# Gated linear-attention layer with causal convolution and a feed-forward branch

A Trainium2 kernel in raw Bass, and a series of changes to it. Each change is traced through the code, then its result is given.

The kernel walks 16 sequences, each as two halves of 256 tokens, and each half as two chunks of 128. The tensor engine writes feed-forward products into the four `fb` PSUM banks and projections, attention products and state updates into the four banks of `abx`, named `ab[0]` to `ab[3]`. The scalar engine evaluates activations and writes the high parts of split operands. The vector engine writes the low parts, merges the attention levels into `att` and does the normalisations, the Pool engine computes the powers, and the sync queue moves `x`, the output and streamed weights. Each engine runs its own loop, ordered by semaphores; `Signal.at` computes most of their targets from sequence, half and count.

## The inputs

The reference program's inputs, by name, type and shape:

~~~text
L0_attn_hidden_states: float32 [16, 512, 256]
L0_attn_up_w: float32 [512, 256]
L0_attn_gate_w: float32 [512, 256]
L0_attn_conv_w: float32 [512, 4]
L0_attn_conv_b: float32 [512]
L0_attn_q_w: float32 [64, 512]
L0_attn_k_w: float32 [64, 512]
L0_attn_g_w: float32 [64, 512]
L0_attn_g_b: float32 [64]
L0_attn_tau_w: float32 [64, 512]
L0_attn_tau_b: float32 [64]
L0_attn_ig_w1: float32 [16, 512]
L0_attn_ig_w2: float32 [512, 16]
L0_attn_ig_b2: float32 [512]
L0_attn_residual_weight: float32 [512]
L0_attn_norm_weight: float32 [512]
L0_attn_down_w: float32 [256, 512]
L0_ffn_w1_w: float32 [1024, 256]
L0_ffn_w1_s: float32 [1024]
L0_ffn_w2_w: float32 [1024, 256]
L0_ffn_w2_s: float32 [1024]
L0_ffn_h1_w: float32 [1024, 1024]
L0_ffn_h1_s: float32 [1024]
L0_ffn_h2_w: float32 [1024, 1024]
L0_ffn_h2_s: float32 [1024]
L0_ffn_w3_w: float32 [256, 1024]
L0_ffn_w3_s: float32 [256]
~~~

## The kernel

This version passes the check below. Parts that the changes do not touch are left out, as marked.

~~~python
from contextlib import ExitStack
import concourse.bass as bass
import numpy as np
from concourse import mybir
F32 = mybir.dt.float32
F32R = mybir.dt.float32r
ALU = mybir.AluOpType
ACT = mybir.ActivationFunctionType
P = 128
B, T, H = 16, 512, 256
DI, K, R, W = 512, 64, 16, 4
F = 1024
CH = 128
NC = 2
N = CH * NC
HALVES = T // N
HB, DB, FB = H // P, DI // P, F // P
LEVELS = 7
UP = CH // 2
MOVING = 3 * CH // 2
STEP = (32, 8, 2)
EPS = 1e-5
KEPS2 = 1e-24
STAGE = 1024
SLOTS = 8
LOG_DEG = 10
CHUNKS = (["up"] + [f"w1{k}" for k in range(2)] + [f"w2{k}" for k in range(2)] + ["gate", "proj", "comb"]
          + [f"h1{k}" for k in range(8)] + ["down"] + [f"h2{k}" for k in range(8)] + ["w30", "w31"])
Z = 32
ZK = 2 * Z + R + 1
COMB = CHUNKS.index("comb")
SPLIT = {"up": 0, "gate": 1, "proj": 2, "down": 3}
LOADS = [(n, m) for n in ("w1", "h1", "h2") for m in range(FB)] + [("w3", 0), ("w3", 1)]
WHOLE = {n: i for i, n in enumerate(c for c in CHUNKS if c not in SPLIT and c != "comb")}
def log1p_ratio():
    e = (np.cos(np.pi * (np.arange(400) + 0.5) / 400) + 1) / 2
    c = np.polynomial.Chebyshev.fit(e, np.log1p(e) / e, LOG_DEG, domain=[0, 1])
    return [float(x) for x in c.convert(kind=np.polynomial.Polynomial).coef]
class Signal:
    def __init__(self, sem, per_half, primed=0):
        self.sem, self.n, self.primed = sem, per_half, primed
    def at(self, half, k=None):
        seq, place = half
        k = self.n if k is None else k
        return seq * (HALVES * self.n) + (place * self.n + k + self.primed)
class SeqSignal:
    def __init__(self, sem, per_seq):
        self.sem, self.n = sem, per_seq
    def at(self, seq, k=None):
        return seq * self.n + (self.n if k is None else k)
def layer_program(nc, x, stage_w, ig1t, ig2t, convw, convb, projb, resw, normw, s1, s2, sh1, sh2, s3, ident,
                  masks, out):
    ctx = ExitStack()
    with ctx:
        def sb(name, shape, dt=F32):
            return ctx.enter_context(nc.sbuf_tensor(name, shape, dt))
        def sig(name, per_half, primed=0):
            return Signal(ctx.enter_context(nc.semaphore(name)), per_half, primed)
        def seq_sig(name, per_seq):
            return SeqSignal(ctx.enter_context(nc.semaphore(name)), per_seq)
        def sem(name):
            return ctx.enter_context(nc.semaphore(name))
        def at_same_place(name, shape, dt, place):
            return nc.alloc_sbuf_tensor_at(name, shape, dt, offset=place)
        def next_place():
            return -(-nc.sbuf_base // 32) * 32
        def lie_off(blocks):
            gap = (wwhole_place + 64 * blocks - next_place()) % 512
            if gap:
                sb(f"gap{next_place()}", [P, gap // 4])
# ... lines 71 to 135 left out
        mv = sb("mv", [P, NC, 2])
        varp, rstd = sb("varp", [P, NC]), sb("rstd", [P, NC])
        ssk, rkn = sb("ssk", [P, NC]), sb("rkn", [P, NC])
        msq, rms = sb("msq", [P, NC]), sb("rms", [P, NC])
        later_k, earlier_q = sb("later_k", [P, 1]), sb("earlier_q", [P, 1])
        k_sq, nb = sb("k_sq", [P, CH]), sb("nb", [P, 4])
        fb = [ctx.enter_context(nc.psum_tensor(f"fb{i}", [P, 512], F32)) for i in range(4)]
        abx = ctx.enter_context(nc.psum_tensor("ab", [P, 4, 512], F32))
        ab = [abx[:, i, :] for i in range(4)]
        lev_out = [abx[:, 0:2, 0:CH], abx[:, 2:4, CH:CH + MOVING], abx[:, 0:2, CH:CH + MOVING]]
        pair_out = abx[:, 0:2, CH + MOVING:]
        const_in = sem("const_in")
        stage_in = [sem(f"stage_in{i}") for i in range(SLOTS)]
        prep_act, prep_dve, prep_pe, prep_pool = sem("prep_act"), sem("prep_dve"), sem("prep_pe"), sem("prep_pool")
        flag_pe, flag_dve, ig2_d = sem("flag_pe"), sem("flag_dve"), sem("ig2_d")
        block_d = sem("block_d")
        stream_in = [sem(f"stream_in{i}") for i in range(2)]
        x_in = [sem(f"x_in{i}") for i in range(HALVES)]
        x_out = [sem(f"x_out{i}") for i in range(HALVES)]
        up_mm, z_mm, l1_mm, gate_mm = sig("up_mm", 2), sig("z_mm", 1), sig("l1_mm", FB), sig("gate_mm", 2)
# ... lines 156 to 186 left out
        G_ABS = 2 * NC + 1
        G_POLY = G_ABS + LOG_DEG + 2
# ... lines 189 to 193 left out
        CONSTS = [(ig1w, ig1t), (ig2raw, ig2t), (convw_s, convw), (convb_s, convb), (projb_s, projb), (resw_s, resw),
                  (normw_s, normw), (s1_s, s1), (s2_s, s2), (sh1_s, sh1), (sh2_s, sh2), (s3_s, s3), (ident_s, ident),
                  (pair_mask, masks[:, LEVELS - 1, :])]
        def stage_slot(n):
            return (sgate[:].rearrange("p d t -> p (d t)"), shift[:].rearrange("p d t -> p (d t)"),
                    v[:].rearrange("p c d -> p (c d)"), raw[:].rearrange("p a b t -> p (a b t)"), stage_more[:, 0, :], stage_more[:, 1, :],
                    mixed[:], small[:, 0:STAGE])[n % SLOTS]
        def rows(c):
            return slice(c * K, (c + 1) * K)
        kx, qs = t3[rows(1), :], small[rows(0), UP + 4 * CH:UP + 6 * CH].rearrange("p (c t) -> p c t", c=NC)
        def later(ap, m, r):
            return ap.rearrange("p (s t) -> p s t", t=4 * m)[:, :, (r + 1) * m:]
        def streamed(ap, m, r):
            first, n = (0, 3, 5)[r] * CH // 4, (3 - r) * CH // 4
            return ap[..., first:first + n].rearrange("p (s t) -> p s t" if len(ap.shape) == 2 else "p c (s t) -> p c s t", t=(3 - r) * m)
        def rounds(engine):
            return nc.Fori(0, B - 1, engines=[engine.engine], hint_back_edge=True)
        block = ctx.enter_context(nc.Block())
        @block.sync
        def _(sp):
# ... lines 214 to 223 left out
            def load_weights(me, i):
# ... lines 225 to 238 left out
                sp.dma_start(dst, src).then_inc(stream_in[i % 2], 16)
            def half(seq, p, last, exact):
                me = (seq, p)
                if not (last and p == HALVES - 1):
                    if p == 0:
                        sp.wait_ge(x_out[1], seq * 16 + 16)
                        sp.dma_start(xin[:, 1, :, :], x[seq * HALVES + 1]).then_inc(x_in[1], 16)
                    else:
                        sp.wait_ge(x_out[0], seq * 16 + 16)
                        sp.dma_start(xin[:, 0, :, :], x[seq * HALVES + HALVES]).then_inc(x_in[0], 16)
                if not exact:
                    for i in range(len(LOADS)):
                        load_weights(me, i)
                sp.wait_ge(fin_d.sem, fin_d.at(me))
                sp.dma_start(out[seq * HALVES + p], xin[:, p, :, :]).then_inc(x_out[p], 16)
            def sequences(exact):
                with rounds(sp) as seq:
                    for p in range(HALVES):
                        half(seq, p, False, exact)
                for p in range(HALVES):
                    half(B - 1, p, True, exact)
# ... lines 260 to 274 left out
            def normalise(me):
                pool.wait_ge(var_d.sem, var_d.at(me))
                pool.tensor_tensor(rstd[:], varp[:], minus_half[:], ALU.pow).then_inc(rstd_d.sem, 1)
            def half(seq, p, last):
                me = (seq, p)
                pool.wait_ge(qk_ev.sem, qk_ev.at(me, 2 * NC))
                pool.tensor_tensor(k_sq[:], k_s, k_s, ALU.mult).then_inc(ksq_d.sem, 1)
                pool.wait_ge(ss_d.sem, ss_d.at(me))
                pool.tensor_tensor(rkn[:], ssk[:], minus_half[:], ALU.pow).then_inc(rkn_d.sem, 1)
                if not (last and p == HALVES - 1):
                    normalise(me)
                pool.wait_ge(msq_d.sem, msq_d.at(me))
                pool.tensor_tensor(rms[:], msq[:], minus_half[:], ALU.pow).then_inc(rms_d.sem, 1)
# ... lines 288 to 294 left out
        def _(pe):
            def wide(o, pairs, start=True, stop=True):
                for i, (a, b) in enumerate(pairs):
                    mm = pe.matmul(o, a, b, start=start and i == 0, stop=stop and i == len(pairs) - 1)
                return mm
            def three(whi_b, wlo_b, ah, al):
                return [(whi_b, ah), (whi_b, al), (wlo_b, ah)]
            def split_w(name, k, lo, hi, width):
                i = SPLIT[name]
                return whi[:, i, k * width + lo:k * width + hi], wlo[:, i, k * width + lo:k * width + hi]
            def ffn_weight(exact, name, k, m):
                if exact:
                    return (wwhole[:, WHOLE[f"w3{k // 4}"], (k % 4) * H:(k % 4 + 1) * H] if name == "w3" else
                            wwhole[:, WHOLE[f"{name}{k}"], m * P:(m + 1) * P])
                if name == "w3":
                    return stream[:, LOADS.index((name, k // 4)) % 2, (k % 4) * H:(k % 4 + 1) * H]
                if name == "w2":
                    name, k = "w1", HB + k
                return stream[:, LOADS.index((name, m)) % 2, k * P:(k + 1) * P]
            def loaded(exact, me, name, m):
                if not exact:
                    seq, p = me
                    i = LOADS.index((name, m))
                    per_half = len(LOADS) // 2
                    pe.wait_ge(stream_in[i % 2], seq * (16 * HALVES * per_half) + 16 * (p * per_half + i // 2 + 1))
            def parts(exact, *aps):
                return aps if exact else tuple(a.bitcast(F32) for a in aps)
            up, w10 = whi[:, SPLIT["up"], :], wwhole[:, WHOLE["w10"], :]
            def plain(bank, count, weights_at=0, moving_at=0):
                for i in range(count):
                    w, t = weights_at + (i // 2 % 6) * P, moving_at + (i % 2) * N
                    pe.matmul(fb[bank][:, 0:N], up[:, w:w + P], w10[:, t:t + N], start=(i == 0), stop=(i == count - 1))
            def narrow(bank, count):
                for i in range(count):
                    pe.matmul(fb[bank][0:R, 0:N], up[:, 0:R], w10[:, 0:N], start=True, stop=True)
            def shifted(bank, places):
                for i, (weights_at, moving_at) in enumerate(places):
                    narrow((bank + i) % 4, 2)
                    plain((bank + i) % 4, 14, weights_at, moving_at)
            pe.wait_ge(prep_act, CHUNKS.index("w10") + 1)
            plain(3, 34)
            shifted(0, [(0, 16), (0, 32)])
            pe.wait_ge(const_in, 16 * len(CONSTS))
            pe.wait_ge(stage_in[COMB % SLOTS], 16 * (COMB // SLOTS + 1))
            for h in range(HB):
                for d in range(DB):
                    mm = pe.matmul(ab[0][:, h * R:(h + 1) * R], stage_slot(COMB)[:, d * H + h * P:d * H + (h + 1) * P],
                                   ig1w[:, d, :], start=(d == 0), stop=(d == DB - 1))
            mm.then_inc(prep_pe, 1)
            def ln_transpose(me, first=False):
                pe.wait_ge(xn_d.sem, xn_d.at(me))
                if not first and me[1] == 0:
                    pe.wait_ge(kd_lo.sem, kd_lo.at(me[0]))
                for h in range(HB):
                    for c in range(NC):
                        mm = pe.transpose(ab[2][:, h * N + c * CH:h * N + (c + 1) * CH], xn[:, c, h * P:(h + 1) * P], ident_s[:])
                mm.then_inc(ln_mm.sem, 1)
            shifted(2, [(0, 48), (0, 64), (0, 80), (0, 96)])
            ln_transpose((0, -1), True)
            shifted(2, [(0, 112), (0, 128), (0, 8), (8, 8), (16, 0), (32, 0), (64, 0), (80, 160), (24, 104), (16, 96)])
            def half(seq, p, last, exact):
                me, prev = (seq, p), (seq, p - 1)
                xh, xl = xnth, xntl
                pe.wait_ge(ln_hi.sem, ln_hi.at(prev))
                pe.wait_ge(ln_lo.sem, ln_lo.at(prev))
                pairs = []
                for k in range(HB):
                    pairs += three(combh[:, k, :], combl[:, k, :], xh[:, k, :], xl[:, k, :])
                wide(ab[2][0:R, 0:N], pairs).then_inc(z_mm.sem, 1)
                for b in range(2):
                    pe.wait_ge(o_d.sem, o_d.at(prev, b + 1))
# ... lines 366 to 371 left out
                def layer1(m):
                    if m in (0, 2):
                        pe.wait_ge(fin_d.sem, fin_d.at(prev, m // 2 + 1))
                    elif m == 1:
                        pe.wait_ge(msq_d.sem, msq_d.at(prev))
                    elif m >= 4:
                        pe.wait_ge(l1_d.sem, l1_d.at(me, m - 3))
                    loaded(exact, me, "w1", m)
                    for j, w in enumerate(("w1", "w2")):
                        pairs = []
                        for k in range(HB):
                            wb = ffn_weight(exact, w, k, m)
                            pairs += [(wb, a) for a in parts(exact, xh[:, k, :], xl[:, k, :])]
                        mm = wide(fb[m % 4][:, j * N:(j + 1) * N], pairs)
                    mm.then_inc(l1_mm.sem, 1)
                def gate(b):
                    if b == 0:
                        pe.wait_ge(z_lo.sem, z_lo.at(me))
                    else:
                        pe.wait_ge(fin_d.sem, fin_d.at(prev))
                    for m in (2 * b, 2 * b + 1):
                        pairs = []
                        for k in range(HB):
                            pairs += three(*split_w("gate", k, m * P, (m + 1) * P, DI), xh[:, k, :], xl[:, k, :])
                        mm = wide(ab[2 + b][:, (m % 2) * N:(m % 2 + 1) * N], pairs)
                    mm.then_inc(gate_mm.sem, 1)
# ... lines 398 to 401 left out
                def input_gate(c):
                    if c == 1:
                        pe.wait_ge(gate_ev.sem, gate_ev.at(me))
                    pe.wait_ge(z_lo.sem, z_lo.at(me))
                    pe.matmul(ab[2 + c][:], zs[:, c * CH:(c + 1) * CH], ig2s[:], start=True, stop=True).then_inc(ig_mm.sem, 1)
                for m in range(4, FB):
                    if m == FB - 2:
# ... lines 409 to 418 left out
                pe.wait_ge(shift_lo.sem, shift_lo.at(me))
                pe.wait_ge(tanh_d.sem, tanh_d.at(me, 1))
                for j in range(2):
                    pairs = []
                    for k in range(DB):
                        lo = j * DI + k * P
                        pairs += three(whi[:, SPLIT["proj"], lo:lo + P], wlo[:, SPLIT["proj"], lo:lo + P], parth[:, k, :], partl[:, k, :])
                    mm = wide(ab[2][:, j * N:(j + 1) * N], pairs)
                mm.then_inc(pr_mm.sem, 1)
                def hidden_first(name, ih, il, done, in_hi, in_lo):
                    for m in range(2):
                        loaded(exact, me, name, m)
                    for k in range(FB):
                        if k % 2 == 0:
                            pe.wait_ge(in_hi.sem, in_hi.at(me, k // 2 + 1))
                            pe.wait_ge(in_lo.sem, in_lo.at(me, k // 2 + 1))
                        for m in range(2):
                            wb = ffn_weight(exact, name, k, m)
                            mm = wide(fb[0][:, m * N:(m + 1) * N], [(wb, a) for a in parts(exact, ih[:, k, :], il[:, k, :])],
                                      start=(k == 0 and m == 0), stop=(k == FB - 1 and m == 1))
                            if k == FB - 1:
                                mm.then_inc(done.sem, 1)
                def hidden(name, b, ih, il, done):
                    for m in (2 * b, 2 * b + 1):
                        loaded(exact, me, name, m)
                        for k in range(FB):
                            wb = ffn_weight(exact, name, k, m)
                            mm = wide(fb[b][:, (m % 2) * N:(m % 2 + 1) * N],
                                      [(wb, a) for a in parts(exact, ih[:, k, :], il[:, k, :])], start=(k == 0), stop=(k == FB - 1))
                        mm.then_inc(done.sem, 1)
                for b in range(4):
                    pe.wait_ge(l1_d.sem, l1_d.at(me, b + 5))
# ... lines 451 to 456 left out
                if p == 0:
                    pe.wait_ge(score_d.sem, score_d.at(seq))
                    pe.transpose(ab[2][:, 0:P], t5, ident_s[:]).then_inc(kt_mm.sem, 1)
                pe.wait_ge(ksq_d.sem, ksq_d.at(me))
                pe.transpose(ab[2][:, CH + MOVING:2 * CH + MOVING], k_sq[:], ident_s[:]).then_inc(sq_mm.sem, 1)
                pe.wait_ge(kx_d.sem, kx_d.at(me))
                pe.wait_ge(qd_d.sem, qd_d.at(me))
                pe.matmul(ab[3][:, 0:CH], kx, t1[rows(1), :], start=True, stop=True).then_inc(dg_mm.sem, 1)
                pe.wait_ge(v_d.sem, v_d.at(me))
                pe.wait_ge(levq_d.sem, levq_d.at(me))
                pe.wait_ge(levk_d.sem, levk_d.at(me))
                pe.wait_ge(far_d.sem, far_d.at(me))
                for c in range(NC):
                    pe.matmul(pair_out[:, c, :], kg[rows(c), :], pair_q[rows(c), :], start=True, stop=True)
                for i in (2, 1, 0):
                    for c in range(NC):
                        mm = pe.matmul(lev_out[i][:, c, :], lev_k[i][rows(c), :], lev_q[i][rows(c), :], start=True, stop=True)
                mm.then_inc(lv_mm.sem, 1)
                def state_update():
                    pe.wait_ge(kd_hi.sem, kd_hi.at(seq))
                    pe.wait_ge(kd_lo.sem, kd_lo.at(seq))
                    pe.wait_ge(vhi_d.sem, vhi_d.at(me))
                    pe.wait_ge(vlo_d.sem, vlo_d.at(me))
                    pe.wait_ge(cross_lo.sem, cross_lo.at(me))
                    pe.wait_ge(att_d.sem, att_d.at(me, 9))
                    hi_lo = [kd[:, c, :, :].rearrange("p a k -> p (a k)") for c in range(NC)]
                    pe.matmul(ab[3][:], hi_lo[0], vh[:, 0, :], start=True, stop=False)
                    for c in range(NC):
                        pe.matmul(ab[3][rows(0), :], kd[:, c, 0, :], vl[:, c, :], start=False, stop=False)
                    pe.matmul(ab[3][:], hi_lo[1], vh[:, 1, :], start=False, stop=True).then_inc(su_mm.sem, 1)
                def outputs():
                    pe.wait_ge(vhi_d.sem, vhi_d.at(me))
                    pe.wait_ge(vlo_d.sem, vlo_d.at(me))
                    pe.wait_ge(mask_d.sem, mask_d.at(me))
                    pe.wait_ge(cross_lo.sem, cross_lo.at(me))
                    pe.wait_ge(att_d.sem, att_d.at(me))
                    pe.wait_ge(att_sc.sem, att_sc.at(me))
                    pe.wait_ge(att_hi.sem, att_hi.at(me))
                    pe.wait_ge(att_lo.sem, att_lo.at(me))
                    if p == 1:
                        pe.wait_ge(st_lo.sem, st_lo.at(seq))
                        pe.wait_ge(q_lo.sem, q_lo.at(seq))
                    for d in range(DB):
                        o = ab[d // 2][:, (d % 2) * N:(d % 2 + 1) * N]
                        cols = slice(d * P, (d + 1) * P)
                        first = [(vh[:, 0, cols], atth[:]), (vh[:, 0, cols], attl[:]), (vl[:, 0, cols], atth[:])]
                        if p == 1:
                            first += [(stateh[:, cols], qhl), (statel[:, cols], qhl)]
                        wide(o, first, stop=False)
                        mm = pe.matmul(o[:, CH:N], v[:, 1, cols], att[:, 1, :], start=False, stop=True)
                        if d % 2 == 1:
                            mm.then_inc(ot_mm.sem, 1)
                for b in range(4):
                    pe.wait_ge(gelu1_d.sem, gelu1_d.at(me, 2 * b + 2))
                    if b == 0:
                        hidden_first("h2", hid1h, hid1l, h2_mm, hid1_hi, hid1_lo)
                    else:
                        hidden("h2", b, hid1h, hid1l, h2_mm)
                    if b == 2:
# ... lines 516 to 550 left out
                mm.then_inc(rs_mm.sem, 1)
            def sequences(exact):
                with rounds(pe) as seq:
                    for p in range(HALVES):
                        half(seq, p, False, exact)
                for p in range(HALVES):
                    half(B - 1, p, True, exact)
            pe.wait_ge(prep_pool, 4)
            pe.wait_ge(flag_dve, 1)
            pe.matmul(fb[0][0:1, 0:1], inexact_sum[:], ones[:, 0:1], start=True, stop=True).then_inc(flag_pe, 1)
            pe.wait_ge(flag_dve, 2)
            inexact_weights = pe.value_load(general[0:1, 0:1])
# ... lines 563 to 567 left out
        def _(act):
            def ln_high(me):
                act.wait_ge(ln_mm.sem, ln_mm.at(me))
                if me[1] >= 0:
                    act.wait_ge(l1_mm.sem, l1_mm.at(me))
                act.activation(xnth[:], ab[2][:].rearrange("p (h t) -> p h t", h=HB), ACT.Copy).then_inc(ln_hi.sem, 1)
# ... lines 574 to 591 left out
            def half(seq, p, last):
# ... lines 593 to 604 left out
                for part in (0, 2):
                    act.activation(zs[Z * part:Z * part + R, :], ab[2][0:R, 0:N], ACT.Copy).then_inc(z_ev.sem, 1)
                def high(src, dst, b, done):
                    act.activation(dst[:, 2 * b:2 * b + 2, :], src, ACT.Copy).then_inc(done.sem, 1)
                def silu(m):
                    if m == 0:
                        act.wait_ge(fin_d.sem, fin_d.at(prev, 3))
                    act.wait_ge(l1_mm.sem, l1_mm.at(me, m + 1))
                    if m == 2 and p == 1:
                        act.wait_ge(st_lo.sem, st_lo.at(seq))
                    if m >= 4:
                        act.wait_ge(l1_d.sem, l1_d.at(me, m - 3))
                    act.activation(silu1[:, m % 4, :], fb[m % 4][:, 0:N], ACT.Silu, scale=s1_s[:, m:m + 1]).then_inc(silu_d.sem, 1)
                def hid0(b):
                    act.wait_ge(l1_d.sem, l1_d.at(me, 2 * b + 2))
                    high(raw[:, b % 2, :, :], hid0h, b, hid0_hi)
                def gate(b):
                    act.wait_ge(gate_mm.sem, gate_mm.at(me, b + 1))
                    act.activation(sgate[:, 2 * b:2 * b + 2, :], ab[2 + b][:].rearrange("p (d t) -> p d t", d=2), ACT.Silu).then_inc(gate_ev.sem, 1)
                def input_gate(c):
                    act.wait_ge(ig_mm.sem, ig_mm.at(me, c + 1))
                    act.activation(tanhv[:, c, :], ab[2 + c][:], ACT.Tanh, scale=0.5).then_inc(tanh_d.sem, 1)
# ... lines 627 to 652 left out
                for c in range(NC):
                    act.activation(k_s[rows(c), :], ab[2][K:P, c * CH:(c + 1) * CH], ACT.Copy).then_inc(qk_ev.sem, 1)
                for c in range(NC):
                    act.activation(q_s[rows(c), :], ab[2][0:K, c * CH:(c + 1) * CH], ACT.Copy, scale=0.5 * K ** -0.5).then_inc(qk_ev.sem, 1)
                act.wait_ge(v_d.sem, v_d.at(me))
                used = NC if p == 0 else 1
# ... lines 659 to 679 left out
                def gelu(mm, scales, dst, b, done, done_hi, free):
                    act.wait_ge(mm.sem, mm.at(me, 2 * b + 2))
                    if free is not None:
                        act.wait_ge(*free)
                    for j in range(2):
                        act.activation(raw[:, b % 2, j, :], fb[b][:, j * N:(j + 1) * N], ACT.Gelu,
                                       scale=scales[:, 2 * b + j:2 * b + j + 1]).then_inc(done.sem, 1)
                    act.wait_ge(done.sem, done.at(me, 2 * b + 2))
                    high(raw[:, b % 2, :, :], dst, b, done_hi)
                for b in range(4):
                    lo = (hid0_lo, b + 3) if b < 2 else (hid1_lo, b - 1)
                    gelu(h1_mm, sh1_s, hid1h, b, gelu1_d, hid1_hi, (lo[0].sem, lo[0].at(me, lo[1])))
                if p == 1:
                    act.wait_ge(qs_d.sem, qs_d.at(seq))
                    act.activation(qhl[rows(0), :].rearrange("p (c t) -> p c t", c=NC), qs, ACT.Copy).then_inc(q_hi.sem, 1)
                act.wait_ge(rkn_d.sem, rkn_d.at(me))
                act.activation(atth[:, 1, :], ab[3][:, 0:CH], ACT.Copy, scale=rkn[:, 0:1]).then_inc(cross_hi.sem, 1)
# ... lines 697 to 699 left out
                for b in range(4):
# ... lines 701 to 705 left out
                    if b == 0:
                        act.wait_ge(att_d.sem, att_d.at(me))
                        act.activation(att[:, 1, :], att[:, 1, :], ACT.Copy, scale=rkn[:, 1:2]).then_inc(att_sc.sem, 1)
                        act.activation(atth[:, 0, :], att[:, 0, :], ACT.Copy, scale=rkn[:, 0:1]).then_inc(att_hi.sem, 1)
                    if b == 2 and p == 0:
                        act.wait_ge(su_mm.sem, su_mm.at(seq))
                        act.activation(state_low, ab[3][rows(1), :], ACT.Copy).then_inc(st_copy.sem, 1)
                if not (last and p == HALVES - 1):
                    ln_high(me)
                act.activation(sq[:], sgate[:], ACT.Square).then_inc(sq_d.sem, 1)
                if p == 0:
                    act.wait_ge(st_sum.sem, st_sum.at(seq))
                    act.activation(stateh[rows(0), :], state, ACT.Copy)
                    act.activation(stateh[rows(1), :], state, ACT.Copy).then_inc(st_hi.sem, 1)
            act.wait_ge(prep_dve, len(CHUNKS))
            with rounds(act) as seq:
# ... lines 722 to 726 left out
        def _(dve):
            poly = log1p_ratio()
            for s in (o_d, fin_d, msq_d, halo_d, w3_mm):
                dve.sem_inc(s.sem, s.primed)
            def low(dst, src, hi):
                return dve.tensor_tensor(dst, src, hi.bitcast(F32), ALU.subtract)
            def statistics(me):
                seq, p = me
                if p == -1:
                    nxt = 0
                    dve.wait_ge(x_in[0], 16)
                else:
                    nxt = 1 - p
                    dve.wait_ge(x_in[nxt], seq * 16 + (16 if p == 0 else 32))
                for c in range(NC):
                    dve.bn_stats(stats[:, c, :], xin[:, nxt, c, :]).then_inc(stat_d.sem, 1)
            def variances(me):
                for c in range(NC):
                    ag = dve.bn_aggr(mv[:, c, :], stats[:, c, :])
                ag.then_inc(stat_d.sem, 1)
                dve.wait_ge(stat_d.sem, stat_d.at(me, 3))
                dve.tensor_scalar(varp[:], mv[:, :, 1], EPS, None, ALU.add).then_inc(var_d.sem, 1)
            def normalise(me):
                seq, p = me
                nxt = 0 if p == -1 else 1 - p
                dve.wait_ge(rstd_d.sem, rstd_d.at(me))
                for c in range(NC):
                    ts = dve.tensor_scalar(xn[:, c, :], xin[:, nxt, c, :], mv[:, c, 0:1], rstd[:, c:c + 1], ALU.subtract, ALU.mult)
                ts.then_inc(xn_d.sem, 1)
            def ln_low(me):
                dve.wait_ge(ln_hi.sem, ln_hi.at(me))
                low(xntl[:], ab[2][:].rearrange("p (h t) -> p h t", h=HB), xnth[:]).then_inc(ln_lo.sem, 1)
            flags = hid0l[:].rearrange("p (a f) t -> p a (f t)", a=2)
            for n, name in enumerate(CHUNKS):
                if name == "comb":
# ... lines 762 to 781 left out
                    dve.tensor_scalar(projb_half[:], projb_s[:], 0.5, None, ALU.mult)
                    low(combl[:], ab[0][:, 0:HB * R].rearrange("p (h r) -> p h r", h=HB), combh[:]).then_inc(prep_dve, 1)
                    statistics((0, -1))
                    continue
# ... lines 786 to 794 left out
                if name in SPLIT:
# ... lines 796 to 801 left out
                    else:
                        low(wlo[:, SPLIT[name], :], stage_slot(n), whi[:, SPLIT[name], :]).then_inc(prep_dve, 1)
                else:
                    if n > 1:
# ... lines 806 to 810 left out
            dve.wait_ge(flag_pe, 1)
            dve.tensor_copy(general[:], fb[0][0:1, 0:1]).then_inc(flag_dve, 1)
            def half(seq, p, last):
                me, prev = (seq, p), (seq, p - 1)
                def layer1(m):
                    if m >= 4:
                        dve.wait_ge(hid0_lo.sem, hid0_lo.at(me, m // 2 - 1))
                    dve.wait_ge(silu_d.sem, silu_d.at(me, m + 1))
                    dve.scalar_tensor_tensor(raw[:, (m // 2) % 2, m % 2, :], fb[m % 4][:, N:2 * N], s2_s[:, m:m + 1],
                                             silu1[:, m % 4, :], ALU.mult, ALU.mult).then_inc(l1_d.sem, 1)
                def hid0(b):
                    dve.wait_ge(hid0_hi.sem, hid0_hi.at(me, b + 1))
                    low(hid0l[:, 2 * b:2 * b + 2, :], raw[:, b % 2, :, :], hid0h[:, 2 * b:2 * b + 2, :]).then_inc(hid0_lo.sem, 1)
                def conv(j):
                    for d in range(DB):
                        if j == 1:
                            dve.wait_ge(tap0.sem, tap0.at(me, d + 1))
                        else:
                            dve.wait_ge(conv_d.sem, conv_d.at(me, (j - 2) * DB + d + 1))
                        dve.scalar_tensor_tensor(shift[:, d, :], xbuf[:, d, j:j + N], convw_s[:, d, j:j + 1], shift[:, d, :],
                                                 ALU.mult, ALU.add).then_inc(conv_d.sem, 1)
                conv(1)
                dve.wait_ge(z_ev.sem, z_ev.at(me))
                low(zs[Z:Z + R, :], ab[2][0:R, 0:N], zs[0:R, :]).then_inc(z_lo.sem, 1)
                conv(2)
                layer1(0)
                layer1(1)
                conv(3)
                layer1(2)
                layer1(3)
                hid0(0)
                layer1(4)
                dve.wait_ge(shift_hi.sem, shift_hi.at(me))
                low(partl[:], shift[:], parth[:]).then_inc(shift_lo.sem, 1)
                layer1(5)
                hid0(1)
# ... lines 847 to 850 left out
                step = [0]
                def done(ins):
                    step[0] += 1
                    ins.then_inc(gs.sem, 1)
                def need(k):
                    dve.wait_ge(gs.sem, gs.at(me, k))
# ... lines 857 to 919 left out
                dve.wait_ge(dec_d.sem, dec_d.at(me))
                dve.tensor_tensor(kx, kg[rows(0), :], t5[rows(0), :], ALU.mult).then_inc(kx_d.sem, 1)
                dve.tensor_tensor(t1, q_s, t1, ALU.mult).then_inc(qd_d.sem, 1)
                if p == 0:
                    dve.wait_ge(kx_d.sem, kx_d.at(me))
                    dve.scalar_tensor_tensor(t5, kg, later_k[:], t5, ALU.mult, ALU.mult).then_inc(score_d.sem, 1)
                dve.wait_ge(far_d.sem, far_d.at(me))
                dve.tensor_tensor(lev_k[0][:, 0:96], lev_k[0][:, 0:96], kg[:, 0:96], ALU.mult)
# ... lines 928 to 931 left out
                for i in (1, 2):
                    for r in range(3):
                        dve.tensor_tensor(streamed(lev_q[i], STEP[i], r), streamed(lev_q[i], STEP[i], r), later(q_s, STEP[i], r), ALU.mult)
                dve.tensor_tensor(pair_q[:, 0:UP], lev_1, q_s.rearrange("p (u two) -> p u two", two=2)[:, :, 1], ALU.mult).then_inc(levq_d.sem, 1)
                both = work[:, CH:3 * CH].rearrange("p (l t) -> p l t", l=2)
                dve.tensor_tensor(both, both, kg.unsqueeze(1).to_broadcast([P, 2, CH]), ALU.mult).then_inc(levk_d.sem, 1)
                def hidden_low(dst, hi, b, done_hi, done_lo):
                    dve.wait_ge(done_hi.sem, done_hi.at(me, b + 1))
                    low(dst[:, 2 * b:2 * b + 2, :], raw[:, b % 2, :, :], hi[:, 2 * b:2 * b + 2, :]).then_inc(done_lo.sem, 1)
                merged = [0]
                def merge(ins):
                    merged[0] += 1
                    ins.then_inc(att_d.sem, 1)
                def merge_before():
                    dve.wait_ge(att_d.sem, att_d.at(me, merged[0]))
                def pairs():
                    dve.wait_ge(lv_mm.sem, lv_mm.at(me))
                    dve.tensor_tensor(mprod, pair_out[:, :, 0:UP], pair_mask[:].unsqueeze(1).to_broadcast([P, NC, UP]),
                                      ALU.mult).then_inc(mask_d.sem, 1)
                    merge(dve.tensor_tensor(att[:], pair_out[:, :, UP:], ident_s[:].unsqueeze(1).to_broadcast([P, NC, CH]), ALU.mult))
                    dve.wait_ge(mask_d.sem, mask_d.at(me))
                    merge_before()
                    odd_t = att[:].rearrange("p c (u two) -> p c u two", two=2)[:, :, :, 1]
                    merge(dve.tensor_tensor(odd_t, odd_t, mprod, ALU.add))
                def fours(i, r):
                    m = STEP[i]
                    merge_before()
                    upper = att[:].rearrange("p c (s t) -> p c s t", t=4 * m)[:, :, :, (r + 1) * m:]
                    merge(dve.scalar_tensor_tensor(upper, streamed(lev_out[i], m, r), sub_block[2 - i][:, r:r + 1],
                                                   upper, ALU.mult, ALU.add))
                def within(i):
                    m = 4 * STEP[i]
                    merge_before()
                    a = att[:].rearrange("p c (g r) -> p c g r", r=m)
                    blocks = in_block[3 - i][:].unsqueeze(1).unsqueeze(3).to_broadcast([P, NC, CH // m, m])
                    merge(dve.tensor_tensor(a, a, blocks, ALU.mult))
                def thirty_twos():
                    merge_before()
                    dve.tensor_copy(att[0:32, :, 32:64], lev_out[0][96:128, :, 0:32])
                    dve.tensor_copy(att[0:64, :, 64:128], lev_out[0][0:64, :, 32:96])
                    merge(dve.tensor_copy(att[64:96, :, 96:128], lev_out[0][64:96, :, 96:128]))
                hidden_low(hid1l, hid1h, 0, hid1_hi, hid1_lo)
                if p == 1:
                    dve.wait_ge(qd_d.sem, qd_d.at(me))
                    dve.tensor_scalar(qs[:, 0, :], t1[rows(0), :], 1.0, None, ALU.mult)
                    dve.tensor_scalar(qs[:, 1, :], t1[rows(1), :], earlier_q[rows(1), :], None, ALU.mult).then_inc(qs_d.sem, 1)
                hidden_low(hid1l, hid1h, 1, hid1_hi, hid1_lo)
                dve.wait_ge(sq_mm.sem, sq_mm.at(me))
                dve.wait_ge(lv_mm.sem, lv_mm.at(me))
                dve.tensor_reduce(ssk[:], ab[2][:, CH + MOVING:2 * CH + MOVING].rearrange("p (c k) -> p c k", c=NC), mybir.AxisListType.X,
                                  ALU.add).then_inc(sq_k.sem, 1)
                dve.wait_ge(sq_k.sem, sq_k.at(me))
                dve.tensor_scalar(ssk[:], ssk[:], KEPS2, None, ALU.max).then_inc(ss_d.sem, 1)
                hidden_low(hid1l, hid1h, 2, hid1_hi, hid1_lo)
                hidden_low(hid1l, hid1h, 3, hid1_hi, hid1_lo)
                pairs()
                for r in range(3):
                    fours(2, r)
                dve.wait_ge(rkn_d.sem, rkn_d.at(me))
                dve.wait_ge(vhi_d.sem, vhi_d.at(me))
                used = NC if p == 0 else 1
                low(vl[:, 0:used, :], v[:, 0:used, :], vh[:, 0:used, :]).then_inc(vlo_d.sem, 1)
                if p == 1:
                    dve.wait_ge(q_hi.sem, q_hi.at(seq))
                    low(qhl[rows(1), :].rearrange("p (c t) -> p c t", c=NC), qs,
                        qhl[rows(0), :].rearrange("p (c t) -> p c t", c=NC)).then_inc(q_lo.sem, 1)
                dve.wait_ge(cross_hi.sem, cross_hi.at(me))
                dve.scalar_tensor_tensor(attl[:, 1, :], ab[3][:, 0:CH], rkn[:, 0:1], atth[:, 1, :].bitcast(F32), ALU.mult,
# ... lines 1000 to 1017 left out
                def outputs(b):
                    dve.wait_ge(ot_mm.sem, ot_mm.at(me, b + 1))
                    for d in (2 * b, 2 * b + 1):
                        o = dve.scalar_tensor_tensor(shift[:, d, :], shift[:, d, :], resw_s[:, d:d + 1], ab[b][:, (d % 2) * N:(d % 2 + 1) * N],
                                                     ALU.mult, ALU.add)
                    o.then_inc(o_d.sem, 1)
# ... lines 1024 to 1033 left out
                if p == 0:
                    dve.wait_ge(st_copy.sem, st_copy.at(seq))
                    dve.tensor_tensor(state, ab[3][rows(0), :], state_low, ALU.add).then_inc(st_sum.sem, 1)
                dve.wait_ge(xg_hi.sem, xg_hi.at(me))
                low(partl[:], sgate[:], parth[:]).then_inc(xg_lo.sem, 1)
                hidden_low(hid0l, hid0h, 3, hid2_hi, hid2_lo)
                if not (last and p == HALVES - 1):
# ... lines 1041 to 1044 left out
                for c in range(NC):
                    dve.tensor_tensor(ffn[:, c, :], fb[2 * c][:, 0:H], s3_s[:], ALU.mult).then_inc(fin_d.sem, 1)
                dve.wait_ge(fin_d.sem, fin_d.at(me, 2))
                dve.tensor_tensor(xin[:, p, :, :], xin[:, p, :, :], ffn[:], ALU.add).then_inc(fin_d.sem, 1)
                if p == 0:
                    dve.wait_ge(st_hi.sem, st_hi.at(seq))
                    low(statel[rows(0), :], state, stateh[rows(0), :])
                    low(statel[rows(1), :], state, stateh[rows(0), :]).then_inc(st_lo.sem, 1)
                dve.wait_ge(rs_mm.sem, rs_mm.at(me))
                dve.tensor_scalar(msq[:], fb[1][:, 0:NC], 1.0 / DI, EPS, ALU.mult, ALU.add).then_inc(msq_d.sem, 1)
                dve.wait_ge(fin_d.sem, fin_d.at(me, 3))
                dve.wait_ge(rms_d.sem, rms_d.at(me))
# ... lines 1057 to 1064 left out
def kernel(**inputs):
# ... lines 1066 to 1070 left out
    def blocks(w):
        t = w.T.reshape(-1, P, w.shape[0])
        return t.transpose(1, 0, 2).reshape(P, -1)
    def columns(s):
        return s.reshape(-1, P).T
# ... lines 1076 to 1108 left out
    for name, v in arrays.items():
        arrays[name] = v = _np.ascontiguousarray(v)
        args.append(nc.dram_tensor(name, v.shape, _mybir.dt.from_np(v.dtype), kind="ExternalInput").ap())
    args[0] = args[0].rearrange("b h c p d -> (b h) p c d")
    out = nc.dram_tensor("out", (B, HALVES, NC, P, H), F32, kind="ExternalOutput").ap()
# ... lines 1114 to 1117 left out
~~~

## The check

Each version is built for the chip and then run in the instruction-level simulator with its race detector on. The run must end, and the outputs must be finite and agree with the reference within bounds. A version can fail by a data race (a PSUM bank conflict among them), a semaphore race, a deadlock, NaN or inf, wrong values, a read of memory that it has not written, or a refusal by the build. The simulator fills memory that was never written with NaN and refuses most reads of bytes that still belong to an earlier tile.

## Change 1, to the kernel above

~~~diff
--- before.py
+++ after.py
@@ -320,20 +320,12 @@
             def parts(exact, *aps):
                 return aps if exact else tuple(a.bitcast(F32) for a in aps)
             up, w10 = whi[:, SPLIT["up"], :], wwhole[:, WHOLE["w10"], :]
-            def plain(bank, count, weights_at=0, moving_at=0):
+            def plain(bank, count):
                 for i in range(count):
-                    w, t = weights_at + (i // 2 % 6) * P, moving_at + (i % 2) * N
+                    w, t = i // 2 % 6 * P, i % 2 * N
                     pe.matmul(fb[bank][:, 0:N], up[:, w:w + P], w10[:, t:t + N], start=(i == 0), stop=(i == count - 1))
-            def narrow(bank, count):
-                for i in range(count):
-                    pe.matmul(fb[bank][0:R, 0:N], up[:, 0:R], w10[:, 0:N], start=True, stop=True)
-            def shifted(bank, places):
-                for i, (weights_at, moving_at) in enumerate(places):
-                    narrow((bank + i) % 4, 2)
-                    plain((bank + i) % 4, 14, weights_at, moving_at)
             pe.wait_ge(prep_act, CHUNKS.index("w10") + 1)
             plain(3, 34)
-            shifted(0, [(0, 16), (0, 32)])
             pe.wait_ge(const_in, 16 * len(CONSTS))
             pe.wait_ge(stage_in[COMB % SLOTS], 16 * (COMB // SLOTS + 1))
             for h in range(HB):
@@ -349,9 +341,8 @@
                     for c in range(NC):
                         mm = pe.transpose(ab[2][:, h * N + c * CH:h * N + (c + 1) * CH], xn[:, c, h * P:(h + 1) * P], ident_s[:])
                 mm.then_inc(ln_mm.sem, 1)
-            shifted(2, [(0, 48), (0, 64), (0, 80), (0, 96)])
             ln_transpose((0, -1), True)
-            shifted(2, [(0, 112), (0, 128), (0, 8), (8, 8), (16, 0), (32, 0), (64, 0), (80, 160), (24, 104), (16, 96)])
+            plain(2, 96)
             def half(seq, p, last, exact):
                 me, prev = (seq, p), (seq, p - 1)
                 xh, xl = xnth, xntl
~~~

The change removes `narrow` and `shifted`, drops the offsets of `plain`, and replaces the start-up matmuls around `ln_transpose` by one `plain(2, 96)`. Two things are to be checked: whether every `fb` bank that loses start-up writes is written by a `start=True` matmul before it is read or accumulated into, and whether all slices of `up` and `w10` that `plain` reads are complete at its `prep_act` wait.

`plain(3, 34)` still writes `fb[3]` and `plain(2, 96)` writes `fb[2]`; `fb[0]` and `fb[1]` lose every write that `shifted` made. The flag matmul into `fb[0][0:1, 0:1]` has `start=True`, and `tensor_copy` reads that one element behind `flag_pe`. In each half `layer1(m)` calls `wide` twice with the default `start=True` into `fb[m % 4]`, columns 0:256 and 256:512, on 128 partitions, and `silu(m)` reads only after `l1_mm.at(me, m + 1)`. A `start=True` matmul clears its bank's written-bits and overwrites, so what a bank held before enters no sum.

`CHUNKS.index("w10") + 1` is 2, and "up" and "w10" are the first two chunks. The weight offset `i // 2 % 6 * P` takes 0 to 640, so `up[:, 0:768]`; the moving offset is 0 or 256, so `w10[:, 0:512]`. The 34 trips of the unchanged `plain(3, 34)` already visit all six weight blocks and both moving blocks behind that wait. `plain(2, 96)` reads this same set later on the same queue, and the reads at shifted offsets are gone.

Verdict: it passes the check.

Result: the version passed the check.

## Change 2, to the kernel above

~~~diff
--- before.py
+++ after.py
@@ -142,8 +142,6 @@
         fb = [ctx.enter_context(nc.psum_tensor(f"fb{i}", [P, 512], F32)) for i in range(4)]
         abx = ctx.enter_context(nc.psum_tensor("ab", [P, 4, 512], F32))
         ab = [abx[:, i, :] for i in range(4)]
-        lev_out = [abx[:, 0:2, 0:CH], abx[:, 2:4, CH:CH + MOVING], abx[:, 0:2, CH:CH + MOVING]]
-        pair_out = abx[:, 0:2, CH + MOVING:]
         const_in = sem("const_in")
         stage_in = [sem(f"stage_in{i}") for i in range(SLOTS)]
         prep_act, prep_dve, prep_pe, prep_pool = sem("prep_act"), sem("prep_dve"), sem("prep_pe"), sem("prep_pool")
@@ -467,10 +465,11 @@
                 pe.wait_ge(levk_d.sem, levk_d.at(me))
                 pe.wait_ge(far_d.sem, far_d.at(me))
                 for c in range(NC):
-                    pe.matmul(pair_out[:, c, :], kg[rows(c), :], pair_q[rows(c), :], start=True, stop=True)
+                    pe.matmul(ab[2 + c][:, CH:CH + MOVING], kg[rows(c), :], pair_q[rows(c), :], start=True, stop=True)
                 for i in (2, 1, 0):
+                    first, n = (0, CH, CH + MOVING)[i], (CH, MOVING, MOVING)[i]
                     for c in range(NC):
-                        mm = pe.matmul(lev_out[i][:, c, :], lev_k[i][rows(c), :], lev_q[i][rows(c), :], start=True, stop=True)
+                        mm = pe.matmul(ab[c][:, first:first + n], lev_k[i][rows(c), :], lev_q[i][rows(c), :], start=True, stop=True)
                 mm.then_inc(lv_mm.sem, 1)
                 def state_update():
                     pe.wait_ge(kd_hi.sem, kd_hi.at(seq))
@@ -478,7 +477,7 @@
                     pe.wait_ge(vhi_d.sem, vhi_d.at(me))
                     pe.wait_ge(vlo_d.sem, vlo_d.at(me))
                     pe.wait_ge(cross_lo.sem, cross_lo.at(me))
-                    pe.wait_ge(att_d.sem, att_d.at(me, 9))
+                    pe.wait_ge(att_d.sem, att_d.at(me, 2))
                     hi_lo = [kd[:, c, :, :].rearrange("p a k -> p (a k)") for c in range(NC)]
                     pe.matmul(ab[3][:], hi_lo[0], vh[:, 0, :], start=True, stop=False)
                     for c in range(NC):
@@ -946,9 +945,9 @@
                     dve.wait_ge(att_d.sem, att_d.at(me, merged[0]))
                 def pairs():
                     dve.wait_ge(lv_mm.sem, lv_mm.at(me))
-                    dve.tensor_tensor(mprod, pair_out[:, :, 0:UP], pair_mask[:].unsqueeze(1).to_broadcast([P, NC, UP]),
+                    dve.tensor_tensor(mprod, abx[:, 2:4, CH:CH + UP], pair_mask[:].unsqueeze(1).to_broadcast([P, NC, UP]),
                                       ALU.mult).then_inc(mask_d.sem, 1)
-                    merge(dve.tensor_tensor(att[:], pair_out[:, :, UP:], ident_s[:].unsqueeze(1).to_broadcast([P, NC, CH]), ALU.mult))
+                    merge(dve.tensor_tensor(att[:], abx[:, 2:4, CH + UP:CH + MOVING], ident_s[:].unsqueeze(1).to_broadcast([P, NC, CH]), ALU.mult))
                     dve.wait_ge(mask_d.sem, mask_d.at(me))
                     merge_before()
                     odd_t = att[:].rearrange("p c (u two) -> p c u two", two=2)[:, :, :, 1]
@@ -956,8 +955,9 @@
                 def fours(i, r):
                     m = STEP[i]
                     merge_before()
+                    first = (0, CH, CH + MOVING)[i]
                     upper = att[:].rearrange("p c (s t) -> p c s t", t=4 * m)[:, :, :, (r + 1) * m:]
-                    merge(dve.scalar_tensor_tensor(upper, streamed(lev_out[i], m, r), sub_block[2 - i][:, r:r + 1],
+                    merge(dve.scalar_tensor_tensor(upper, streamed(abx[:, 0:2, first:first + MOVING], m, r), sub_block[2 - i][:, r:r + 1],
                                                    upper, ALU.mult, ALU.add))
                 def within(i):
                     m = 4 * STEP[i]
@@ -967,17 +967,17 @@
                     merge(dve.tensor_tensor(a, a, blocks, ALU.mult))
                 def thirty_twos():
                     merge_before()
-                    dve.tensor_copy(att[0:32, :, 32:64], lev_out[0][96:128, :, 0:32])
-                    dve.tensor_copy(att[0:64, :, 64:128], lev_out[0][0:64, :, 32:96])
-                    merge(dve.tensor_copy(att[64:96, :, 96:128], lev_out[0][64:96, :, 96:128]))
+                    dve.tensor_copy(att[0:32, :, 32:64], abx[96:128, 0:2, 0:32])
+                    dve.tensor_copy(att[0:64, :, 64:128], abx[0:64, 0:2, 32:96])
+                    merge(dve.tensor_copy(att[64:96, :, 96:128], abx[64:96, 0:2, 96:128]))
                 hidden_low(hid1l, hid1h, 0, hid1_hi, hid1_lo)
                 if p == 1:
                     dve.wait_ge(qd_d.sem, qd_d.at(me))
                     dve.tensor_scalar(qs[:, 0, :], t1[rows(0), :], 1.0, None, ALU.mult)
                     dve.tensor_scalar(qs[:, 1, :], t1[rows(1), :], earlier_q[rows(1), :], None, ALU.mult).then_inc(qs_d.sem, 1)
                 hidden_low(hid1l, hid1h, 1, hid1_hi, hid1_lo)
+                dve.wait_ge(dg_mm.sem, dg_mm.at(me))
                 dve.wait_ge(sq_mm.sem, sq_mm.at(me))
-                dve.wait_ge(lv_mm.sem, lv_mm.at(me))
                 dve.tensor_reduce(ssk[:], ab[2][:, CH + MOVING:2 * CH + MOVING].rearrange("p (c k) -> p c k", c=NC), mybir.AxisListType.X,
                                   ALU.add).then_inc(sq_k.sem, 1)
                 dve.wait_ge(sq_k.sem, sq_k.at(me))
~~~

The change moves the pair products to `ab[2]` and `ab[3]` and all level products to `ab[0]` and `ab[1]`, lowers `state_update`'s `att_d` count to 2, and replaces the `lv_mm` wait before `ssk` by `dg_mm`. Two things are to be checked: whether the second merge follows the last read of `ab[3]`, and whether no matmul writes bank `ab[2]` while the `ssk` reduction reads it.

`pairs()` reads the pair columns of `abx[:, 2:4, ...]` twice: into `mprod`, which increments `mask_d`, and in the first merge. The second merge touches only `att` and `mprod`, and waits for `mask_d` and for one `att_d`. Of `abx`, `fours` and `thirty_twos` now read banks 0:2 alone. An `att_d` count of 2 therefore follows every read of pair products in `ab[3]`.

The tensor queue transposes `k_sq` into `ab[2]` columns 320:448 (`sq_mm`), writes `ab[3]` (`dg_mm`), and then, behind `v_d`, `levq_d`, `levk_d` and `far_d`, issues the pair matmul with `c` = 0 into `ab[2]` columns 128:320. The `tensor_reduce` into `ssk` waits for `dg_mm` and `sq_mm`, both incremented ahead of that matmul, and increments none of the four that the matmul waits for. Each uses 128 partitions of one bank, and the Trainium skill's PSUM page counts a collision by bank and quadrant, disjoint columns included. The two race.

`pairs()` also reads `ab[3]` unordered against the scalar read into `atth[:, 1, :]`, but it stands after the reduction, which is met first.

Verdict: it fails with a data race.

Result: the version failed with a data race.

~~~text
PsumBankConflict: PSUM bank conflict (core 0): DVE READ(ab) and the earlier PE WRITE(ab) both use PSUM bank 6, partitions 0-31, and nothing orders them: the earlier instruction is PE instruction #587 and engine DVE is only synchronized with PE instructions through #586. Two engines may not access one 2048-byte PSUM bank within the same 32-partition quadrant at the same time, reads included and whether or not their bytes overlap (here partitions 0-127 on PE and 0-127 on DVE): the bank is one single-ported RAM per partition and the hardware does not arbitrate. On trn2 the NEFF runs to completion and NRT reports TRAINIUM_NC_ERROR_TYPE_PSUM_COLLISION (NRT_EXEC_COMPLETED_WITH_ERR, code 1004), a colliding read can return corrupted data and a colliding Activation or DVE write is mostly dropped; measured for every pairing of a PE write, an Activation read or write and a DVE read or write in one block, clean across quadrants and across banks. Order the two with a semaphore wait, or put them on different banks. (neuron-cc's scheduler fences such pairs, in a pass concourse does not run; Tile serializes the accesses to each PSUM bank.)
[cut]
~~~

## Change 3, to the kernel above

~~~diff
--- before.py
+++ after.py
@@ -976,8 +976,8 @@
                     dve.tensor_scalar(qs[:, 0, :], t1[rows(0), :], 1.0, None, ALU.mult)
                     dve.tensor_scalar(qs[:, 1, :], t1[rows(1), :], earlier_q[rows(1), :], None, ALU.mult).then_inc(qs_d.sem, 1)
                 hidden_low(hid1l, hid1h, 1, hid1_hi, hid1_lo)
+                dve.wait_ge(dg_mm.sem, dg_mm.at(me))
                 dve.wait_ge(sq_mm.sem, sq_mm.at(me))
-                dve.wait_ge(lv_mm.sem, lv_mm.at(me))
                 dve.tensor_reduce(ssk[:], ab[2][:, CH + MOVING:2 * CH + MOVING].rearrange("p (c k) -> p c k", c=NC), mybir.AxisListType.X,
                                   ALU.add).then_inc(sq_k.sem, 1)
                 dve.wait_ge(sq_k.sem, sq_k.at(me))
~~~

The change replaces the vector engine's wait on `lv_mm` before the `ssk` reduction by a wait on `dg_mm`. Two things are to be checked: whether no `lev_out[1]` matmul can write bank `ab[2]` while the reduction reads it, and whether the `rkn_d` wait still keeps the scalar engine's read of `ab[3]` into `atth` apart from the `lev_out[1]` matmuls.

After the `dg_mm` matmul the tensor queue issues two pair matmuls into `ab[0]` and `ab[1]`, two for level 2 into the same banks, and then `lev_out[1]`: `c` = 0 into `ab[2]` columns 128:320, `c` = 1 into `ab[3]`. Level 0 follows, and only its last matmul increments `lv_mm`. The reduction into `ssk` reads `ab[2]` columns 320:448 and now waits for `sq_mm` and `dg_mm`, both incremented before the first pair matmul. The matmuls wait for `v_d`, `levq_d`, `levk_d` and `far_d`, none of which the reduction increments. The fifth matmul after `dg_mm` can therefore write `ab[2]` while the reduction reads it, both on 128 partitions. Disjoint columns do not help, because a collision is counted per bank and quadrant. This is a data race.

The scalar read of `ab[3]` into `atth[:, 1, :]` waits for `rkn_d`, which follows `ss_d` and `sq_k`. On the tensor queue that chain now reaches no further than `dg_mm`, so the `c` = 1 matmul of `lev_out[1]` is unordered against it too. The chain starts from the reduction, so the conflict in `ab[2]` is met first.

Verdict: it fails with a data race.

Result: the version failed with a data race.

~~~text
PsumBankConflict: PSUM bank conflict (core 0): DVE READ(ab) and the earlier PE WRITE(ab) both use PSUM bank 6, partitions 0-31, and nothing orders them: the earlier instruction is PE instruction #591 and engine DVE is only synchronized with PE instructions through #586. Two engines may not access one 2048-byte PSUM bank within the same 32-partition quadrant at the same time, reads included and whether or not their bytes overlap (here partitions 0-127 on PE and 0-127 on DVE): the bank is one single-ported RAM per partition and the hardware does not arbitrate. On trn2 the NEFF runs to completion and NRT reports TRAINIUM_NC_ERROR_TYPE_PSUM_COLLISION (NRT_EXEC_COMPLETED_WITH_ERR, code 1004), a colliding read can return corrupted data and a colliding Activation or DVE write is mostly dropped; measured for every pairing of a PE write, an Activation read or write and a DVE read or write in one block, clean across quadrants and across banks. Order the two with a semaphore wait, or put them on different banks. (neuron-cc's scheduler fences such pairs, in a pass concourse does not run; Tile serializes the accesses to each PSUM bank.)
[cut]
~~~

## Change 4, to the kernel above

~~~diff
--- before.py
+++ after.py
@@ -478,7 +478,7 @@
                     pe.wait_ge(vhi_d.sem, vhi_d.at(me))
                     pe.wait_ge(vlo_d.sem, vlo_d.at(me))
                     pe.wait_ge(cross_lo.sem, cross_lo.at(me))
-                    pe.wait_ge(att_d.sem, att_d.at(me, 9))
+                    pe.wait_ge(att_d.sem, att_d.at(me, 2))
                     hi_lo = [kd[:, c, :, :].rearrange("p a k -> p (a k)") for c in range(NC)]
                     pe.matmul(ab[3][:], hi_lo[0], vh[:, 0, :], start=True, stop=False)
                     for c in range(NC):
~~~

The change lowers the `att_d` count that `state_update` waits for, before its matmuls overwrite `ab[3]`, from 9 to 2. Two things are to be checked: whether every merge that reads the `ab[3]` part of `lev_out[1]` is ordered before those matmuls, and whether `state_update`'s remaining waits, `cross_lo` and `vlo_d` among them, cover any such read that the lower count does not.

`lev_out[1]` is `abx[:, 2:4, CH:CH + MOVING]`, so `fours(1, r)` reads columns of `ab[2]` and `ab[3]`. From the definition of `merge` to the instruction that writes `attl[:, 1, :]`, the vector code merges five times: two in `pairs()`, which reads banks 0:2, and three in `fours(2, r)`, which reads `lev_out[2]` in banks 0:2. Each `fours(1, r)` merge is therefore numbered 6 or higher. The old count of 9 leaves room for four merges past those five; a count of 2 is reached inside `pairs()`.

`vlo_d` is incremented by the `low` into `vl`, and `cross_lo` stands for the low part written to `attl[:, 1, :]`; both come before the sixth merge. `kd_hi`, `kd_lo` and `vhi_d` stand for operand copies and count no merge; the line of `kd_lo` is left out, and the old count of 9 is needed only if it comes before the ninth merge. The first `state_update` matmul writes all 512 columns of `ab[3]` on 128 partitions, so it can run while a `fours(1, r)` merge still reads that bank. Tensor write and vector read share every quadrant with no wait between them: a data race.

Verdict: it fails with a data race.

Result: the version failed with a data race.

~~~text
PsumBankConflict: PSUM bank conflict (core 0): PE WRITE(ab) and the earlier DVE READ(ab) both use PSUM bank 7, partitions 0-31, and nothing orders them: the earlier instruction is DVE instruction #154 and engine PE is only synchronized with DVE instructions through #150. Two engines may not access one 2048-byte PSUM bank within the same 32-partition quadrant at the same time, reads included and whether or not their bytes overlap (here partitions 0-127 on DVE and 0-127 on PE): the bank is one single-ported RAM per partition and the hardware does not arbitrate. On trn2 the NEFF runs to completion and NRT reports TRAINIUM_NC_ERROR_TYPE_PSUM_COLLISION (NRT_EXEC_COMPLETED_WITH_ERR, code 1004), a colliding read can return corrupted data and a colliding Activation or DVE write is mostly dropped; measured for every pairing of a PE write, an Activation read or write and a DVE read or write in one block, clean across quadrants and across banks. Order the two with a semaphore wait, or put them on different banks. (neuron-cc's scheduler fences such pairs, in a pass concourse does not run; Tile serializes the accesses to each PSUM bank.)
[cut]
~~~

## Change 5, to the kernel above

~~~diff
--- before.py
+++ after.py
@@ -496,14 +496,14 @@
                     if p == 1:
                         pe.wait_ge(st_lo.sem, st_lo.at(seq))
                         pe.wait_ge(q_lo.sem, q_lo.at(seq))
-                    for d in range(DB):
-                        o = ab[d // 2][:, (d % 2) * N:(d % 2 + 1) * N]
-                        cols = slice(d * P, (d + 1) * P)
+                    out_block = [(ab[d // 2][:, (d % 2) * N:(d % 2 + 1) * N], slice(d * P, (d + 1) * P)) for d in range(DB)]
+                    for d, (o, cols) in enumerate(out_block):
                         first = [(vh[:, 0, cols], atth[:]), (vh[:, 0, cols], attl[:]), (vl[:, 0, cols], atth[:])]
                         if p == 1:
                             first += [(stateh[:, cols], qhl), (statel[:, cols], qhl)]
-                        wide(o, first, stop=False)
-                        mm = pe.matmul(o[:, CH:N], v[:, 1, cols], att[:, 1, :], start=False, stop=True)
+                        wide(o, first, start=(d % 2 == 0), stop=False)
+                    for d, (o, cols) in enumerate(out_block):
+                        mm = pe.matmul(o[:, CH:N], v[:, 1, cols], att[:, 1, :], start=False, stop=(d % 2 == 1))
                         if d % 2 == 1:
                             mm.then_inc(ot_mm.sem, 1)
                 for b in range(4):
~~~

The change sets `start` only for the even block of each bank in `outputs()`, and issues the `att[:, 1, :]` matmuls in a second loop after all four blocks. Two things are to be checked: whether the written-bits let each odd block overwrite old data while the even block's partial sum survives, and whether each `ot_mm` increment follows the last matmul into both blocks of its bank.

Blocks `d` = 0 and 1 lie in `ab[0]`, columns 0:256 and 256:512; `d` = 2 and 3 lie likewise in `ab[1]`. The first matmul of an even block has `start=True`. By the Trainium skill's PSUM page it clears the written-bits of the whole bank over the quadrants written, here all 128 partitions. The even block then sets bits on its own 256 columns. The odd block starts without the flag, finds its 256 columns clear, overwrites the old data there, and accumulates from its second matmul on. No second clear reaches the bank, so the even block's bits stay set and the later `att[:, 1, :]` matmul adds to its columns `CH:N`. An even block now gets no `stop=True`; the same page says that `last_mm` has no observable effect on hardware.

The second loop issues `d` = 0, 1, 2, 3. `ot_mm` rises after `d` = 1 and after `d` = 3, twice per half as before. TensorE completes matmuls in program order, so the first increment follows the final matmul into both halves of `ab[0]`, the second that of `ab[1]`. `outputs(b)` on the vector engine waits for `b + 1` and reads `ab[b]`; the `d` = 2 and 3 matmuls write only `ab[1]` meanwhile.

Verdict: it passes the check.

Result: the version passed the check.
